# A change to a kernel

A Trainium2 kernel in Tile for eight cores. Each change is traced through the code before it is run; then its result is given, and at the end why.

## The inputs

From the reference program:

~~~python
kernel_name = 'mk_seq_preln_d2_jaxref_r4_8cdb87'
~~~

The reference program's inputs, by name, type and shape, before any split over the cores:

~~~text
L0_attn_hidden_states: bfloat16 [4, 512, 512]
L0_attn_Wi: bfloat16 [512, 512]
L0_attn_Wf: bfloat16 [512, 512]
L0_attn_Wg: bfloat16 [512, 512]
L0_attn_g_norm_weight: bfloat16 [512]
L0_attn_Wo: bfloat16 [512, 512]
L0_ffn_w_gate: bfloat16 [2048, 512]
L0_ffn_w_up: bfloat16 [2048, 512]
L0_ffn_w_down: bfloat16 [512, 2048]
L1_attn_Wqkv: bfloat16 [512, 3072]
L1_attn_Wo: bfloat16 [2048, 512]
L1_ffn_W: bfloat16 [512, 512]
L1_ffn_b: bfloat16 [512]
L1_ffn_lora_A: bfloat16 [8, 16, 512]
L1_ffn_lora_B: bfloat16 [8, 512, 16]
L1_ffn_gate_w: bfloat16 [8, 512]
L1_ffn_gate_b: bfloat16 [8]
~~~

## The kernel

This version passes the check below. Lines that stand in the diff are not repeated here, as marked.

~~~python
# ... lines 1 to 3 stand in the diff
from concourse import mybir
from concourse.libnrt import PhysicalAddress, get_dma_mask_from_physical, logical_to_physical_core_id
BF = mybir.dt.bfloat16
F32 = mybir.dt.float32
U32 = mybir.dt.uint32
ACT = mybir.ActivationFunctionType
ALU = mybir.AluOpType
AX = mybir.AxisListType
NPBF = ml_dtypes.bfloat16
ALL8 = ("core_a", "core_b", "hbm")
def input_shard_spec():
    return {
        "L0_attn_hidden_states": (("core_a", "core_b"), None, None),
        "L0_attn_Wi": ("hbm", None),
        "L0_attn_Wf": ("hbm", None),
        "L0_attn_Wg": ("hbm", None),
        "L0_attn_g_norm_weight": ("hbm",),
        "L0_attn_Wo": (None, "hbm"),
        "L0_ffn_w_gate": (ALL8, None),
        "L0_ffn_w_up": (ALL8, None),
        "L0_ffn_w_down": (None, ALL8),
        "L1_attn_Wo": ("hbm", None),
        "L1_ffn_lora_B": (None, ALL8, None),
    }
def _rope_tables():
    half = 64
    fr = 1.0 / 10000.0 ** (np.arange(0, 128, 2, dtype=np.float32) / 128.0)
    ang = np.arange(512, dtype=np.float32)[:, None] * fr[None, :]
    cos, sin = np.cos(ang).T, np.sin(ang).T
# ... lines 33 to 41 stand in the diff
    pid = nc.partition_id()
    par = pid % 2
    PSUM = bass.MemoryType.PSUM
    identc = nc.inline_tensor(np.eye(128, dtype=NPBF), name="identc")
    maskc = nc.inline_tensor((np.triu(np.ones((128, 128)), 1) * -2.3819763e38).astype(NPBF), name="maskc")
# ... lines 47 to 54 stand in the diff
        def W(tag, shape, dt=BF, bufs=2):
            cnt[0] += 1
            return wk.tile(shape, dt, name=f"{tag}_{cnt[0]}", tag=tag, bufs=bufs)
        def P(tag, shape=(128, 512), dt=F32):
            cnt[0] += 1
            return ps.tile(list(shape), dt, name=f"p{tag}{cnt[0]}", tag=tag, bufs={"t": 2, "s": 4, "m": 2}[tag])
        def PB(tag="t"):
            return P(tag, (128, 8, 128), BF)
        vcopy, acopy = nc.vector.tensor_copy, nc.scalar.copy
        flat = lambda a: a.rearrange("p a b -> p (a b)")
        gA = T("gA", [128, 8, 1024])
        uA = T("uA", [128, 8, 1024])
        dA = T("dA", [128, 8, 1088])
        rsq = T("rsq", [128, 4], F32)
        r0 = [T(f"r0_{j}", [128, 512]) for j in range(2)]
        xf = [T(f"xf{j}", [128, 2, 4, 128]) for j in range(2)]
        r1 = [T(f"r1_{j}", [128, 512]) for j in range(2)]
        oall = nc.dram_tensor("oall", [2, 8, 128, 512], BF)
        shared = [gA[:], uA[:], dA[:], rsq[:], r0[0][:], r0[1][:], xf[0][:], xf[1][:], r1[0][:], r1[1][:], oall[:, :, :, :]]
        xt = T("xt", [128, 4, 512])
        xv = ins["L0_attn_hidden_states"][0].rearrange("(t p) d -> p t d", p=128)
        ident = T("ident", [128, 128])
        nc.sync.dma_start(out=xt[:, 0:2, :], in_=xv[:, 0:2, :])
        nc.scalar.dma_start(out=ident[:], in_=identc[:, :])
        nc.sync.dma_start(out=xt[:, 2:4, :], in_=xv[:, 2:4, :])
        gate_on = [None]
        def after(d):
            if gate_on[0] is not None:
                tc.add_manual_dep(d.ins, gate_on[0], mybir.DependencyInfo(mybir.DependencyClass.Sync, mybir.DependencyReason.DATA),
                                  reason="keeps the DMA engines free for the gather")
        def load(name, n, key, eng=None, tag=None):
            t = T(name, [128, n, ins[key].shape[1]], tag=tag)
            after((eng or nc.sync).dma_start(out=t[:], in_=ins[key].rearrange("(t p) d -> p t d", p=128)))
            return t
        fg = load("fg", 2, "L0_ffn_w_gate", nc.scalar, tag="a3")
        wi = load("wi", 2, "L0_attn_Wi", tag="a1")
        wf = load("wf", 2, "L0_attn_Wf", nc.scalar, tag="a0")
        wg = load("wg", 2, "L0_attn_Wg", tag="a2")
        wo = load("wo", 4, "L0_attn_Wo")
        fu = load("fu", 2, "L0_ffn_w_up", tag="a4")
        fd = load("fd", 4, "L0_ffn_w_down")
        lb = T("lb", [64, 8, 16])
        nc.sync.dma_start(out=lb[:], in_=ins["L1_ffn_lora_B"].rearrange("e o r -> o e r"))
        gwb = T("gwb", [128, 2])
        nc.sync.dma_start(out=gwb[:], in_=ins["L0_attn_g_norm_weight"].rearrange("(b p) -> p b", p=128))
        warm = T("warm", [128, 512], tag="d0")
        act0 = T("act0", [128, 2])
        nc.vector.memset(warm[:], 0.0)
        nc.scalar.activation(act0[:, 0:1], warm[:, 0:1], ACT.Silu)
        nh = T("nh", [128, 4], F32)
        ones = T("ones", [128, 1])
        onesq = T("onesq", [128, 128])
        gbr = T("gbr", [1, 136])
        nc.gpsimd.memset(nh[:], -0.5)
        nc.gpsimd.memset(ones[:], 1.0)
        nc.gpsimd.memset(onesq[:], 1.0)
        nc.gpsimd.memset(gbr[:], 0.0)
        wm = P("m")
        for _ in range(9):
            nc.tensor.matmul(wm[:], warm[:, 0:128], warm[:], start=True, stop=True)
        def TW(src, rows, cols, tag="s"):
            p = PB(tag)
            for c in range(cols):
                for r in range(rows):
                    nc.tensor.transpose(p[:, c * rows + r, :], src[:, r, c * 128:(c + 1) * 128], ident[:])
            return flat(p[:])
        def TX(src):
            p = PB()
            for d in range(4):
                nc.tensor.transpose(p[:, d, :], src[:, d * 128:(d + 1) * 128], ident[:])
            return p[:, 0:4, :]
        def rstd(mv, n):
            ve = W("ve", [128, n], F32)
            rs = W("rs", [128, n], F32)
            nc.vector.tensor_scalar(ve[:], mv[:, :, 1], 1e-5, None, ALU.add)
            nc.gpsimd.tensor_tensor(rs[:], ve[:], nh[:, 0:n], ALU.pow)
            return rs
        def bn(st, mv, t, src):
            nc.vector.bn_stats(st[:, t, :], src)
            nc.vector.bn_aggr(mv[:, t, :], st[:, t, :])
        def center(src, mv, rs, t):
            xn = W("xn", [128, 512], bufs=4)
# ... lines 137 to 143 stand in the diff
                    r = lg % 8
                    pp = logical_to_physical_core_id(lg - r + (r ^ 1), arm.node_id_4, trn_type="TRN2")
                    pa = PhysicalAddress.from_phys(pp)
                    mask_ = get_dma_mask_from_physical(me, pp)
                    for s, dst, src in fn(r % 2):
# ... lines 149 to 155 stand in the diff
            xnT = T("xnT", [128, 4, 512], tag="b")
            w0T = T("w0T", [128, 4, 1024], tag="c")
            wfT, wiT, wgT = (w0T[:, k, :].rearrange("p (a b) -> p a b", a=4) for k in range(3))
            woT = w0T[:, 3, :].rearrange("p (a b) -> p a b", a=2)
            gmine = T("gmine", [128, 1024])
            umine = T("umine", [128, 1024])
# ... lines 162 to 172 stand in the diff
            gather(gA, gmine, 0)
            xn0 = center(xt[:, 0, :], mv01, rs01, 0)
            xn1 = center(xt[:, 1, :], mv01, rs01, 1)
            p = TW(wi, 2, 4)
            acopy(w0T[:, 1, :], p)
            pa0 = TX(xn0)
            pa1 = TX(xn1)
            vcopy(xnT[:, :, 0:128], pa0)
            xn2 = center(xt[:, 2, :], mv23, rs23, 0)
            p = TW(wf, 2, 4)
            acopy(w0T[:, 0, :], p)
            xn3 = center(xt[:, 3, :], mv23, rs23, 1)
            vcopy(xnT[:, :, 128:256], pa1)
            pa2 = TX(xn2)
            pa3 = TX(xn3)
            vcopy(xnT[:, :, 256:384], pa2)
            vcopy(xnT[:, :, 384:512], pa3)
            pwg = TW(wg, 2, 4)
            vcopy(w0T[:, 2, :], pwg)
            gw = T("gw", [128, 2], F32)
            nc.gpsimd.tensor_copy(gw[:], gwb[:])
            def proj(wT, eb, tag):
                m = P(tag)
                for d in range(4):
                    nc.tensor.matmul(m[:], wT[:, d, eb * 128:(eb + 1) * 128], xnT[:, d, :], start=d == 0, stop=d == 3)
                return m
            hT = T("hT", [128, 2, 512])
            sq = T("sq", [128, 2, 512], tag="d0")
            so = T("so", [128, 2, 512], tag="d1")
            th, gate, si, nb, o2 = ([W(n, [128, 512], d) for _ in range(2)] for n, d in
                                    (("th", F32), ("gate", F32), ("si", BF), ("PTs", F32), ("pb", F32)))
            def gates(eb, mf):
                nc.scalar.activation(th[eb][:], mf[:], ACT.Tanh, scale=0.5)
                nc.gpsimd.tensor_scalar(gate[eb][:], th[eb][:], 0.5, 0.5, ALU.mult, ALU.add)
            def scan(eb):
                nc.vector.scalar_tensor_tensor(nb[eb][:], th[eb][:], 1.0, si[eb][:], ALU.subtract, ALU.mult)
                nc.vector.tensor_tensor_scan(o2[eb][:], gate[eb][:], nb[eb][:], 0.0, ALU.mult, ALU.subtract)
            mf0 = proj(wfT, 0, "m")
            gates(0, mf0)
            p = TW(wo, 4, 2)
            vcopy(w0T[:, 3, :], p)
            mi0 = proj(wiT, 0, "m")
            nc.scalar.activation(si[0][:], mi0[:], ACT.Silu)
            p = TW(fu, 2, 4)
            vcopy(umine[:], p)
            mf1 = proj(wfT, 1, "s")
            gates(1, mf1)
            scan(0)
            mi1 = proj(wiT, 1, "s")
            nc.scalar.activation(si[1][:], mi1[:], ACT.Silu)
            nc.scalar.activation(so[:, 0, :], o2[0][:], ACT.Silu, scale=0.5)
            mg0 = proj(wgT, 0, "m")
            scan(1)
            nc.scalar.activation(sq[:, 0, :], mg0[:], ACT.Square)
            mg1 = proj(wgT, 1, "m")
            nc.vector.scalar_tensor_tensor(hT[:, 0, :], mg0[:], gw[:, 0:1], so[:, 0, :], ALU.mult, ALU.mult)
            nc.scalar.activation(sq[:, 1, :], mg1[:], ACT.Square)
            nc.scalar.activation(so[:, 1, :], o2[1][:], ACT.Silu, scale=0.5)
            pfd = TW(fd, 4, 2, "t")
            plb = PB()
            nc.tensor.transpose(plb[:, 0, 0:64], lb[:].rearrange("o e r -> o (e r)"), ident[0:64, 0:64])
            parts0 = [T(f"p0_{j}", [128, 2, 512]) for j in range(2)]
            mo4 = [P("s") for _ in range(4)]
            for t in range(4):
                nc.tensor.matmul(mo4[t][:], hT[:, 0, t * 128:(t + 1) * 128], woT[:, 0, :], start=True, stop=False)
            nc.vector.scalar_tensor_tensor(hT[:, 1, :], mg1[:], gw[:, 1:2], so[:, 1, :], ALU.mult, ALU.mult)
            msq = P("m")
            for t in range(4):
                for eb in range(2):
                    nc.tensor.matmul(msq[:, t:t + 1], sq[:, eb, t * 128:(t + 1) * 128], ones[:], start=eb == 0, stop=eb == 1)
            ssq = T("ssq", [128, 4], F32)
            acopy(ssq[:], msq[:, 0:4])
            for t in range(4):
                nc.tensor.matmul(mo4[t][:], hT[:, 1, t * 128:(t + 1) * 128], woT[:, 1, :], start=False, stop=True)
                (acopy, vcopy)[t % 2](parts0[t // 2][:, t % 2, :], mo4[t][:])
            pair(lambda q: [(1, rsq[:], ssq[:])] + [(2 + j, r0[j][:], parts0[j][:, 1 - q, :]) for j in range(2)])
            vcopy(dmine[:, 0:1024], pfd)
            nc.vector.tensor_scalar(dmine[:, 1024:1088], plb[:, 0, 0:64], 0.5, None, ALU.mult)
            gather(uA, umine, 12)
            tot = T("tot", [128, 2], F32)
            rms = T("rms", [128, 2], F32)
            own2 = lambda a: a[:].rearrange("p (j q) -> p j q", q=2)[:, :, bass.ds(par, 1)].squeeze(2)
            nc.vector.tensor_tensor(tot[:], own2(ssq), own2(rsq), ALU.add)
            nc.vector.tensor_scalar(tot[:], tot[:], 1.0 / 512, 1e-5, ALU.mult, ALU.add)
            nc.gpsimd.tensor_tensor(rms[:], tot[:], nh[:, 0:2], ALU.pow)
            gather(dA, dmine, 13)
            gate_on[0] = cc.last_trigger.ins.name
            s0 = [W("s0", [128, 512]) for _ in range(2)]
            x1 = [T(f"x1b{j}", [128, 512], F32) for j in range(2)]
            for j in range(2):
                nc.vector.tensor_tensor(s0[j][:], parts0[j][:, bass.ds(par, 1), :].squeeze(1), r0[j][:], ALU.add)
            qkv = T("qkv", [128, 4, 1536])
            wq = ins["L1_attn_Wqkv"].rearrange("(t p) c -> p t c", p=128)
# ... lines 266 to 272 stand in the diff
            l1w = load("l1w", 4, "L1_ffn_W", tag="b")
            la = T("la", [128, 512])
# ... lines 275 to 281 stand in the diff
            bb = T("bb", [128, 512])
            after(nc.sync.dma_start(out=bb[:], in_=ins["L1_ffn_b"][:].partition_broadcast(128)))
            x1T = T("x1T", [128, 4, 256])
            st1 = W("st", [128, 2, 6], F32)
            mv1 = [W("mv1", [128, 1, 2], F32) for _ in range(2)]
            def mkx1(j):
                nc.vector.scalar_tensor_tensor(x1[j][:], s0[j][:], rms[:, j:j + 1], xt[:, bass.ds(par + 2 * j, 1), :].squeeze(1),
                                               ALU.mult, ALU.add)
                nc.vector.bn_stats(st1[:, j, :], x1[j][:])
            mkx1(0)
            nc.vector.bn_aggr(mv1[0][:, 0, :], st1[:, 0, :])
            rsa = rstd(mv1[0], 1)
            mkx1(1)
            xa = center(x1[0][:], mv1[0], rsa, 0)
            nc.vector.bn_aggr(mv1[1][:, 0, :], st1[:, 1, :])
            rsb = rstd(mv1[1], 1)
            p = TX(xa)
            acopy(x1T[:, :, 0:128], p)
            xb_ = center(x1[1][:], mv1[1], rsb, 0)
            p = TX(xb_)
            acopy(x1T[:, :, 128:256], p)
            aT = T("aT", [128, 8, 2, 256], tag="c")
            def hidden(src, r, tag):
                m = P(tag, (128, 2, 256))
                for hb in range(2):
                    for d in range(4):
                        c = d * 256 + hb * 128
                        nc.tensor.matmul(m[:, hb, :], src[:, r, c:c + 128], x1T[:, d, :], start=d == 0, stop=d == 3)
                return m
            for r in range(8):
                m = hidden(gA, r, "s")
                nc.scalar.activation(aT[:, r, :, :], m[:], ACT.Silu)
            nc.scalar.activation(act0[:, 1:2], aT[:, 7, 0, 0:1], ACT.Exp)
            for r in range(8):
                m = hidden(uA, r, "s")
                nc.vector.tensor_tensor(aT[:, r, :, :], m[:], aT[:, r, :, :], ALU.mult)
            x2 = [T(f"x2_{j}", [128, 512], F32, tag=f"a{j}") for j in range(2)]
            xo = [T(f"xo{j}", [128, 4, 128]) for j in range(2)]
            l1T = T("l1T", [128, 4, 512])
            lgT = T("lgT", [128, 4, 136])
            def down(j, lo, hi, m):
                for k in range(lo, hi):
                    r, hb = k // 2, k % 2
                    nc.tensor.matmul(m[:], aT[:, r, hb, j * 128:(j + 1) * 128], dA[:, r, hb * 512:(hb + 1) * 512],
                                     start=k == 0, stop=k == 15)
            def ln_a(src):
                st = W("st", [128, 1, 6], F32)
# ... lines 329 to 338 stand in the diff
            mva, rsa = ln_a(x2[0][:])
            md1 = P("m")
            down(1, 0, 11, md1)
            xa = center(x2[0][:], mva, rsa, 0)
            p = TX(xa)
            send_x(0, p)
            down(1, 11, 16, md1)
            nc.vector.tensor_tensor(x2[1][:], md1[:], x1[1][:], ALU.add)
            mvb, rsb = ln_a(x2[1][:])
            def l1_half(h):
                p = PB()
                for c in range(2):
                    for r in range(4):
                        nc.tensor.transpose(p[:, c * 4 + r, :], l1w[:, r, (2 * h + c) * 128:(2 * h + c + 1) * 128], ident[:])
# ... lines 353 to 358 stand in the diff
            V = T("V", [128, 4, 256], tag="d1")
            parts = [T(f"p1_{j}", [128, 2, 512]) for j in range(2)]
            x3 = [T(f"x3b{j}", [128, 512], F32, tag=f"a{2+j}") for j in range(2)]
            def qk(j, u, tag="m"):
                m = P(tag, (128, 2, 256))
                for h in range(2):
                    for d in range(4):
                        c = u * 256 + h * 128
                        nc.tensor.matmul(m[:, h, :], qkv[:, d, c:c + 128], xf[j][:, :, d, :], start=d == 0, stop=d == 3)
# ... lines 368 to 374 stand in the diff
                t2 = W("t2", [128, 512])
                dst = KT[:, :, tok] if u == 4 else QT[:, 2 * u:2 * u + 2, tok]
# ... lines 377 to 458 stand in the diff
                nc.vector.tensor_tensor(xs[j][:], x2[j][:], parts[j][:, bass.ds(par, 1), :].squeeze(1), ALU.add)
            fin = T("fin", [128, 1024], tag="a4")
            def lora(j, last):
                nc.vector.tensor_tensor(x3[j][:], xs[j][:], r1[j][:], ALU.add)
                mv, rs = ln_a(x3[j][:])
                yield
                xb = W("xa", [128, 512], F32)
                nc.gpsimd.tensor_tensor(xb[:], x3[j][:], bb[:], ALU.add)
                xn = center(x3[j][:], mv, rs, 0)
                yield
                p = TX(xn)
                xT = W("x3T", [128, 4, 128])
                acopy(xT[:], p)
                yield
                ml = P("m")
                nc.tensor.matmul(ml[:, 0:136], onesq[0:1, :], gbr[:], start=True, stop=False)
                for d in range(4):
                    nc.tensor.matmul(ml[:, 0:136], xT[:, d, :], lgT[:, d, :], start=False, stop=d == 3)
                if last:
                    lgx = ml
                else:
                    lgx = W("lgx", [128, 136], F32)
                    acopy(lgx[:], ml[:, 0:136])
                mo = P("m") if last else None
                if last:
                    for d in range(4):
                        nc.tensor.matmul(mo[:], xT[:, d, :], l1T[:, d, :], start=d == 0, stop=False)
                yield
                lg = lgx[:, 128:136]
                m8 = W("m8", [128, 8], F32)
                i8 = W("i8", [128, 8], U32)
                nc.vector.max(m8[:], lg)
                nc.vector.max_index(i8[:], m8[:], lg)
                dv = W("dv", [128, 1], F32)
                nc.vector.tensor_tensor(dv[:], m8[:, 0:1], m8[:, 1:2], ALU.subtract)
                tg = W("tg", [128, 1], F32)
                nc.scalar.activation(tg[:], dv[:], ACT.Tanh, scale=0.5)
                if8 = W("if8", [128, 8], F32)
                vcopy(if8[:], i8[:])
                yield
                wa = W("wa", [128, 2, 8], F32)
                for k in range(2):
                    nc.vector.tensor_scalar(wa[:, k, :], iota[:], if8[:, k:k + 1], None, ALU.is_equal)
                sm = W("sm", [128, 2, 8], F32)
                nc.vector.tensor_tensor(sm[:, 0, :], wa[:, 0, :], wa[:, 1, :], ALU.add)
                nc.vector.tensor_tensor(sm[:, 1, :], wa[:, 0, :], wa[:, 1, :], ALU.subtract)
                yield
                ww = W("ww", [128, 8], F32)
                nc.vector.scalar_tensor_tensor(ww[:], sm[:, 1, :], tg[:], sm[:, 0, :], ALU.mult, ALU.add)
                gx = W("gx", [128, 128])
                nc.vector.tensor_tensor(gx[:].rearrange("p (e r) -> p e r", e=8), lgx[:, 0:128].rearrange("p (e r) -> p e r", e=8),
                                        ww[:].unsqueeze(2).to_broadcast([128, 8, 16]), ALU.mult)
                yield
                p = PB()
                nc.tensor.transpose(p[:, 0, :], gx[:], ident[:])
                gxT = W("gxT", [128, 128])
                vcopy(gxT[:], p[:, 0, :])
                yield
                if not last:
                    mo = P("m")
                    for d in range(4):
                        nc.tensor.matmul(mo[:], xT[:, d, :], l1T[:, d, :], start=d == 0, stop=False)
                nc.tensor.matmul(mo[:], gxT[:], dA[:, :, 1024:1088], start=False, stop=True)
                nc.vector.tensor_tensor(fin[:, j * 512:(j + 1) * 512], mo[:], xb[:], ALU.add)
                send_out(j)
                yield
            def send_out(j):
                for arm in tc.SwitchCoreId([mybir.EngineType.Pool, mybir.EngineType.SP], n=128):
                    me = int(arm)
                    lg = arm.logical
                    r = lg % 8
                    if r:
                        pp = logical_to_physical_core_id(lg - r, arm.node_id_4, trn_type="TRN2")
                        pa = PhysicalAddress.from_phys(pp)
                        mask_ = get_dma_mask_from_physical(me, pp)
                        cc.remote_dma(oall[j, r, :, :], fin[:, j * 512:(j + 1) * 512], remote_sem=cc.sems[8 + 2 * j + r % 2],
                                      pid=pa.pnc, routing_id=pa.rid, dma_engine_mask=mask_)
                    else:
                        cnt_ = [0, 0]
                        for q in range(1, 8):
                            pq = logical_to_physical_core_id(lg + q, arm.node_id_4, trn_type="TRN2")
                            cnt_[q % 2] += bin(get_dma_mask_from_physical(pq, me)).count("1")
                        nc.sync.dma_start(out=out[0, j * 256:j * 256 + 128, :], in_=fin[:, j * 512:(j + 1) * 512])
                        ev = oall[j, 2:8, :, :].rearrange("(b q) p d -> q b p d", q=2)[0]
                        od = oall[j, :, :, :].rearrange("(b q) p d -> q b p d", q=2)[1]
                        cc.wait_inc(cc.sems[8 + 2 * j], cnt_[0], acquire=[ev])
# ... lines 545 to 581 stand in the diff
                    nc.tensor.transpose(p[:, d, :], la[:, d * 128:(d + 1) * 128], ident[:])
# ... lines 583 to 635 stand in the diff
                pass
~~~

## The check

Each version is built for the chip and then run in the instruction-level simulator with its race detector on. The run must end, and the outputs must be finite and agree with the reference within bounds. A version can fail by a data race, a semaphore race, a deadlock, NaN or inf, wrong values, a read of memory that it has not written, or a refusal by the build. The simulator fills memory that was never written with NaN and refuses most reads of bytes that still belong to an earlier tile. Tile gives a tile its slot at its first write; tiles of one tag take their slots in the order in which the code first writes them, while other ready work may be reordered; a deadlock over slots is found when the kernel is built. The race detector takes semaphore waits and drains, with what follows from them, as order. Queue order serves between TensorE's matmuls and transposes, except in the row-tile case below; on another engine it does not order a compute instruction's write after an earlier compute instruction's read, whatever the distance. It also counts as data races, when nothing orders them, two engines on one PSUM bank and 32-partition quadrant, reads included; two matmuls from different row tiles of one tiling mode into one bank and quadrant; and two Pool instructions in which different Q7 cores both read or both write the same 16 partitions, the cores being counted from each operand's start partition. A wait on an engine's compute instruction covers its earlier compute instructions. Most reads of SBUF or PSUM bytes last written under another tensor's name are refused, padding included.

## Change 1, to the kernel above

~~~diff
--- before.py
+++ after.py
@@ -1,3 +1,4 @@
+from contextlib import ExitStack
 import ml_dtypes
 import numpy as np
 import concourse.bass as bass
@@ -33,9 +34,9 @@
     c = np.concatenate([cos, cos], 0)
     s = np.concatenate([sin, -sin], 0)
     sc = 128.0 ** -0.5
-    t = np.stack([c * sc, s * sc, c, s], 1)
-    t = t.reshape(128, 4, 2, 1, 256)
-    return np.ascontiguousarray(t.reshape(128, 4 * 512)).astype(NPBF)
+    t = np.stack([c * sc, s * sc, c, s, -s * sc, -s], 1)
+    t = t.reshape(128, 6, 2, 1, 256)
+    return np.ascontiguousarray(t.reshape(128, 6 * 512)).astype(NPBF)
 def kernel(tc, ins, outs):
     nc = tc.nc
     out = outs[0]
@@ -47,8 +48,9 @@
     ropec = nc.inline_tensor(_rope_tables(), name="ropec")
     iotac = nc.inline_tensor(np.tile(np.arange(8, dtype=np.float32), (128, 1)), name="iotac")
     with tc.tile_pool(name="sb", bufs=1) as sb, tc.tile_pool(name="wk", bufs=2) as wk, \
-            tc.tile_pool(name="ps", bufs=1, space=PSUM) as ps, \
-            tc.manual_schedule(engines={mybir.EngineType.PE, mybir.EngineType.Activation, mybir.EngineType.DVE, mybir.EngineType.Pool}):
+            tc.tile_pool(name="ps", bufs=1, space=PSUM) as ps, ExitStack() as manual:
+        manual.enter_context(tc.manual_schedule(engines={mybir.EngineType.PE, mybir.EngineType.Activation,
+                                                         mybir.EngineType.DVE, mybir.EngineType.Pool}))
         def T(name, shape, dt=BF, tag=None):
             return sb.tile(shape, dt, name=name, **({"tag": tag, "bufs": 1} if tag else {}))
         cnt = [0]
@@ -137,7 +139,7 @@
             nc.vector.tensor_scalar(xn[:], src, mv[:, t, 0:1], rs[:, t:t + 1], ALU.subtract, ALU.mult)
             return xn
         with tc.collective(replica_groups=[list(range(8))], shared_outs=shared, sems=14) as cc:
-            def pair(fn):
+            def pair(fn, ns=None):
                 for arm in tc.SwitchCoreId([mybir.EngineType.Pool], n=128):
                     me = int(arm)
                     lg = arm.logical
@@ -149,7 +151,7 @@
                         cc.remote_dma(dst, src, remote_sem=cc.sems[s], pid=pa.pnc, routing_id=pa.rid, dma_engine_mask=mask_)
                 n = bin(mask_).count("1")
                 for s, dst, src in fn(0):
-                    cc.wait_inc(cc.sems[s], n, acquire=[dst])
+                    cc.wait_inc(cc.sems[s], n, acquire=[dst], expected_ns=ns)
             def gather(dst, src, s):
                 inc = cc.remote_dma_broadcast_einops(dst[:], src[:], remote_sem=cc.sems[s], repeat="R p f -> S p R f")
                 cc.wait_inc(cc.sems[s], inc, acquire=[dst[:]])
@@ -162,11 +164,15 @@
             dmine = T("dmine", [128, 1088])
             st01, st23 = (W("st", [128, 2, 6], F32) for _ in range(2))
             mv01, mv23 = (W("mv", [128, 2, 2], F32) for _ in range(2))
-            bn(st01, mv01, 0, xt[:, 0, :])
-            bn(st01, mv01, 1, xt[:, 1, :])
+            nc.vector.bn_stats(st01[:, 0, :], xt[:, 0, :])
+            nc.vector.bn_stats(st01[:, 1, :], xt[:, 1, :])
+            nc.vector.bn_stats(st23[:, 0, :], xt[:, 2, :])
+            nc.vector.bn_aggr(mv01[:, 0, :], st01[:, 0, :])
+            nc.vector.bn_aggr(mv01[:, 1, :], st01[:, 1, :])
+            nc.vector.bn_stats(st23[:, 1, :], xt[:, 3, :])
             rs01 = rstd(mv01, 2)
-            bn(st23, mv23, 0, xt[:, 2, :])
-            bn(st23, mv23, 1, xt[:, 3, :])
+            nc.vector.bn_aggr(mv23[:, 0, :], st23[:, 0, :])
+            nc.vector.bn_aggr(mv23[:, 1, :], st23[:, 1, :])
             rs23 = rstd(mv23, 2)
             p = TW(fg, 2, 4)
             acopy(gmine[:], p)
@@ -266,7 +272,7 @@
             after(nc.sync.dma_start(out=qkv[:, :, 1024:1280], in_=wq[:, :, bass.ds(par * 256 + 2048, 256)]))
             after(nc.sync.dma_start(out=qkv[:, :, 0:1024], in_=wq[:, :, bass.ds(par * 1024, 1024)]))
             after(nc.sync.dma_start(out=qkv[:, :, 1280:1536], in_=wq[:, :, bass.ds(par * 256 + 2560, 256)]))
-            rope = T("rope", [128, 4, 2, 256])
+            rope = T("rope", [128, 6, 2, 256])
             after(nc.sync.dma_start(out=rope[:].rearrange("p a b c -> p (a b c)"), in_=ropec[:, :]))
             mask = T("mask", [128, 128])
             after(nc.sync.dma_start(out=mask[:], in_=maskc[:, :]))
@@ -275,7 +281,6 @@
             after(nc.sync.dma_start(out=la[:], in_=ins["L1_ffn_lora_A"].rearrange("e r d -> (e r) d")))
             gtw = T("gtw", [8, 512])
             after(nc.sync.dma_start(out=gtw[:], in_=ins["L1_ffn_gate_w"][:, :]))
-            woA = load("woA", 8, "L1_attn_Wo")
             iota = T("iota", [128, 8], F32)
             after(nc.sync.dma_start(out=iota[:], in_=iotac[:, :]))
             after(nc.sync.dma_start(out=gbr[:, 128:136], in_=ins["L1_ffn_gate_b"][:].partition_broadcast(1)))
@@ -329,10 +334,10 @@
                 mv = W("mv1", [128, 1, 2], F32)
                 bn(st, mv, 0, src)
                 return mv, rstd(mv, 1)
-            def send_x(j, p):
+            def send_x(j, p, ns=None):
                 vcopy(xo[j][:], p)
                 acopy(xf[j][:, bass.ds(par, 1), :, :].squeeze(1), p)
-                pair(lambda q: [(4 + j, xf[j][:, q, :, :], xo[j][:])])
+                pair(lambda q: [(4 + j, xf[j][:, q, :, :], xo[j][:])], ns)
             md0 = P("m")
             down(0, 0, 16, md0)
             nc.vector.tensor_tensor(x2[0][:], md0[:], x1[0][:], ALU.add)
@@ -353,6 +358,9 @@
                 acopy(flat(l1T[:, 2 * h:2 * h + 2, :]), flat(p[:]))
             l1_half(0)
             xb_ = center(x2[1][:], mvb, rsb, 0)
+            manual.close()
+            woA = uA[:, :, 0:512]
+            nc.sync.dma_start(out=woA, in_=ins["L1_attn_Wo"].rearrange("(t p) d -> p t d", p=128))
             QT = gA[:, :, 0:512]
             aoT = gA[:, :, 512:1024]
             KT = T("KT", [128, 2, 512], tag="d0")
@@ -368,7 +376,7 @@
                 raw = W("raw", [128, 512], bufs=3)
                 acopy(raw[:], flat(m[:]))
                 return raw
-            def rope_(j, u, raw, pool):
+            def rope_(j, u, raw, pool, swap):
                 k = 2 if u == 4 else 0
                 tok = slice(256 * j, 256 * j + 256)
                 t1 = W("t1", [128, 512])
@@ -377,82 +385,84 @@
                 r3, a3, b3 = (z[:].rearrange("p (a b) -> p a b", a=2) for z in (raw, t1, t2))
                 tb = lambda lo, hi, kk: rope[lo:hi, kk, j, :].unsqueeze(1).to_broadcast([hi - lo, 2, 256])
                 (nc.gpsimd if pool else nc.vector).tensor_tensor(a3, r3, tb(0, 128, k), ALU.mult)
-                nc.vector.tensor_tensor(b3[0:64], r3[64:128], tb(64, 128, k + 1), ALU.mult)
-                nc.vector.tensor_tensor(b3[64:128], r3[0:64], tb(0, 64, k + 1), ALU.mult)
-                return dst, a3, b3
-            def rope_end(z):
-                nc.vector.tensor_tensor(z[0], z[1], z[2], ALU.add)
+                if swap:
+                    sw = W("sw", [128, 512])
+                    nc.sync.dma_start(out=sw[0:64, :], in_=raw[64:128, :])
+                    nc.sync.dma_start(out=sw[64:128, :], in_=raw[0:64, :])
+                    nc.vector.tensor_tensor(b3, sw[:].rearrange("p (a b) -> p a b", a=2), tb(0, 128, 4 if u < 4 else 5), ALU.mult)
+                else:
+                    nc.vector.tensor_tensor(b3[0:64], r3[64:128], tb(64, 128, k + 1), ALU.mult)
+                    nc.vector.tensor_tensor(b3[64:128], r3[0:64], tb(0, 64, k + 1), ALU.mult)
+                nc.vector.tensor_tensor(dst, a3, b3, ALU.add)
             def vproj(j, tag="m"):
                 m = P(tag, (128, 2, 256))
                 for q in range(2):
                     for d in range(4):
                         nc.tensor.matmul(m[:, q, :], xf[j][:, q, d, :], qkv[:, d, 1280:1536], start=d == 0, stop=d == 3)
                 acopy(V[:, 2 * j:2 * j + 2, :], m[:])
-            units = [(qt, g) for qt in range(4) for g in range(2)]
+            units = [(0, (0, 1)), (1, (0, 1)), (2, (0,)), (2, (1,)), (3, (0,)), (3, (1,))]
             HPB = (4, 2, 1, 1)
-            stt = {}
-            def S_mm(i):
-                qt, g = units[i]
+            un = [None] * 6
+            def scores(i, gs=None):
+                qt, groups = units[i]
                 K = (qt + 1) * 128
                 n = HPB[qt]
-                ms = []
-                for h0 in range(0, 4, n):
-                    m = P("s", (128, n, K))
-                    for hh in range(n):
-                        h = 4 * g + h0 + hh
-                        nc.tensor.matmul(m[:, hh, :], QT[:, h, qt * 128:(qt + 1) * 128], KT[:, g, 0:K], start=True, stop=False)
-                        nc.tensor.matmul(m[:, hh, qt * 128:K], ident[:], mask[:], start=False, stop=True)
-                    ms.append((h0, m))
-                d = dict(ms=ms, pb=W("pb", [128, 4, 512], bufs=2), nm=W("nm", [128, 4], F32), su=W("su", [128, 4], F32),
-                         rl=W("rl", [128, 4], F32), dg=W("dg", [128, 4, 128]), PT=W("PTs", [128, 4, 4, 128]))
-                stt[i] = d
-            def S_max(i, b):
-                d = stt[i]
-                if b < len(d["ms"]):
-                    h0, m = d["ms"][b]
-                    nc.vector.tensor_reduce(d["nm"][:, h0:h0 + m.shape[1]], m[:], AX.X, ALU.max, negate=True)
-            def S_exp(i, b):
-                d = stt[i]
-                K = (units[i][0] + 1) * 128
-                if b < len(d["ms"]):
-                    h0, m = d["ms"][b]
-                    for hh in range(h0, h0 + m.shape[1]):
-                        nc.scalar.activation(d["pb"][:, hh, 0:K], m[:, hh - h0, :], ACT.Exp, bias=d["nm"][:, hh:hh + 1],
-                                             scale=1.0, accum_out=d["su"][:, hh:hh + 1])
-            def S_norm(i):
-                d = stt[i]
-                nc.vector.reciprocal(d["rl"][:], d["su"][:])
-                nc.gpsimd.tensor_tensor(d["dg"][:], ident[:].unsqueeze(1).to_broadcast([128, 4, 128]),
-                                        d["rl"][:].unsqueeze(2).to_broadcast([128, 4, 128]), ALU.mult)
-            def P_t(i, half, eng):
-                d = stt[i]
-                nk = units[i][0] + 1
-                k0, kn = 2 * half, min(2, nk - 2 * half)
-                if kn > 0:
-                    p = PB()
-                    for kk in range(kn):
-                        for hh in range(4):
-                            nc.tensor.transpose(p[:, kk * 4 + hh, :], d["pb"][:, hh, (k0 + kk) * 128:(k0 + kk + 1) * 128], ident[:])
-                    eng(d["PT"][:, k0:k0 + kn, :, :].rearrange("p a b c -> p (a b c)"), flat(p[:, 0:kn * 4, :]))
-            def O_mm(i):
-                d = stt[i]
-                qt, g = units[i]
-                m = P("m")
-                for kt in range(qt + 1):
-                    nc.tensor.matmul(m[:], V[:, kt, g * 128:(g + 1) * 128], flat(d["PT"][:, kt, :, :]), start=kt == 0, stop=kt == qt)
-                mr = P("m")
-                nc.tensor.matmul(mr[:], onesq[:], flat(d["dg"][:]), start=True, stop=True)
-                rb = W("rb", [128, 512])
-                acopy(rb[:], mr[:])
-                nc.vector.tensor_tensor(aoT[:, 4 * g:4 * g + 4, qt * 128:(qt + 1) * 128], m[:].rearrange("p (a b) -> p a b", a=4),
-                                        rb[:].rearrange("p (a b) -> p a b", a=4), ALU.mult)
+                if un[i] is None:
+                    un[i] = {}
+                for g in gs or groups:
+                    pb = W("pb", [128, 4, 512], bufs=2) if qt >= 2 else W("pbs", [128, 4, 256], bufs=2)
+                    nm, su, rl = (W(t, [128, 4], F32, bufs=4) for t in ("nm", "su", "rl"))
+                    dg = W("dg", [128, 4, 128], bufs=3)
+                    for h0 in range(0, 4, n):
+                        m = P("s", (128, n, K))
+                        for hh in range(n):
+                            h = 4 * g + h0 + hh
+                            nc.tensor.matmul(m[:, hh, :], QT[:, h, qt * 128:(qt + 1) * 128], KT[:, g, 0:K], start=True, stop=False)
+                            nc.tensor.matmul(m[:, hh, qt * 128:K], ident[:], mask[:], start=False, stop=True)
+                        nc.vector.tensor_reduce(nm[:, h0:h0 + n], m[:], AX.X, ALU.max, negate=True)
+                        for hh in range(h0, h0 + n):
+                            nc.scalar.activation(pb[:, hh, 0:K], m[:, hh - h0, :], ACT.Exp, bias=nm[:, hh:hh + 1],
+                                                 scale=1.0, accum_out=su[:, hh:hh + 1])
+                    nc.vector.reciprocal(rl[:], su[:])
+                    nc.gpsimd.tensor_tensor(dg[:], ident[:].unsqueeze(1).to_broadcast([128, 4, 128]),
+                                            rl[:].unsqueeze(2).to_broadcast([128, 4, 128]), ALU.mult)
+                    un[i][g] = [pb, dg, None]
+            ev = [0]
+            def trans(i):
+                qt, groups = units[i]
+                nk = qt + 1
+                for g in groups:
+                    pb = un[i][g][0]
+                    PTs = W("PTs", [128, 4, 4, 128], bufs=2) if qt >= 2 else W("PTq", [128, 2, 4, 128], bufs=2)
+                    un[i][g][2] = PTs
+                    for k0 in range(0, nk, 2):
+                        kn = min(2, nk - k0)
+                        p = PB()
+                        for kk in range(kn):
+                            for hh in range(4):
+                                nc.tensor.transpose(p[:, kk * 4 + hh, :], pb[:, hh, (k0 + kk) * 128:(k0 + kk + 1) * 128], ident[:])
+                        ev[0] += 1
+                        (acopy if k0 else vcopy)(PTs[:, k0:k0 + kn, :, :].rearrange("p a b c -> p (a b c)"), flat(p[:, 0:kn * 4, :]))
+            def values(i):
+                qt, groups = units[i]
+                for g in groups:
+                    pb, dg, PTs = un[i][g]
+                    m = P("m")
+                    for kt in range(qt + 1):
+                        nc.tensor.matmul(m[:], V[:, kt, g * 128:(g + 1) * 128], flat(PTs[:, kt, :, :]), start=kt == 0, stop=kt == qt)
+                    mr = P("t")
+                    nc.tensor.matmul(mr[:], onesq[:], flat(dg[:]), start=True, stop=True)
+                    rb = W("rb", [128, 512])
+                    acopy(rb[:], mr[:])
+                    nc.vector.tensor_tensor(aoT[:, 4 * g:4 * g + 4, qt * 128:(qt + 1) * 128], m[:].rearrange("p (a b) -> p a b", a=4),
+                                            rb[:].rearrange("p (a b) -> p a b", a=4), ALU.mult)
             def wout(qt):
                 m = P("m")
                 for h in range(8):
                     nc.tensor.matmul(m[:], aoT[:, h, qt * 128:(qt + 1) * 128], woA[:, h, :], start=h == 0, stop=h == 7)
                 acopy(parts[qt // 2][:, qt % 2, :], m[:])
             def swap1(j):
-                pair(lambda q: [(6 + j, r1[j][:], parts[j][:, 1 - q, :])])
+                pair(lambda q: [(6 + j, r1[j][:], parts[j][:, 1 - q, :])], 1500)
             xs = [None, None]
             def x3_own(j):
                 xs[j] = W("xa", [128, 512], F32)
@@ -545,37 +555,6 @@
                         nc.sync.dma_start(out=out[1:4, 256 * j:256 * j + 128, :], in_=ev)
                         cc.wait_inc(cc.sems[9 + 2 * j], cnt_[1], acquire=[od])
                         nc.sync.dma_start(out=out[:, 256 * j + 128:256 * j + 256, :], in_=od)
-            raw = qk(0, 4)
-            zK = rope_(0, 4, raw, False)
-            rope_end(zK)
-            p = TX(xb_)
-            send_x(1, p)
-            raw = qk(0, 0, "s")
-            z0 = rope_(0, 0, raw, False)
-            rope_end(z0)
-            raw = qk(0, 1, "s")
-            z1 = rope_(0, 1, raw, True)
-            vproj(0)
-            raw = qk(0, 2, "s")
-            rope_end(z1)
-            z2 = rope_(0, 2, raw, False)
-            rope_end(z2)
-            raw = qk(0, 3, "s")
-            z3 = rope_(0, 3, raw, True)
-            S_mm(0)
-            S_max(0, 0)
-            S_exp(0, 0)
-            rope_end(z3)
-            S_mm(1)
-            S_norm(0)
-            rz = {}
-            def fqk(j, u, pool):
-                def f():
-                    raw = qk(j, u)
-                    rz[u] = rope_(j, u, raw, pool)
-                return f
-            def frope(u):
-                return lambda: rope_end(rz[u])
             def l1_rest():
                 p = PB()
                 for d in range(4):
@@ -583,53 +562,48 @@
                     nc.tensor.transpose(p[:, 4 + d, 0:8], gtw[:, d * 128:(d + 1) * 128], ident[0:8, 0:8])
                 acopy(lgT[:, :, 0:128], p[:, 0:4, :])
                 acopy(lgT[:, :, 128:136], p[:, 4:8, 0:8])
-            gen = [None]
-            def go():
-                if gen[0] is not None:
-                    next(gen[0], None)
-            def step(i, f1=(), f2=(), f3=(), f4=()):
-                nxt = i + 1 < len(units)
-                if nxt:
-                    S_max(i + 1, 0)
-                    S_exp(i + 1, 0)
-                for f in f1:
-                    f()
-                P_t(i, 0, vcopy)
-                if nxt:
-                    S_max(i + 1, 1)
-                    S_exp(i + 1, 1)
-                for f in f2:
-                    f()
-                P_t(i, 1, acopy)
-                if nxt:
-                    S_max(i + 1, 2)
-                    S_exp(i + 1, 2)
-                    S_max(i + 1, 3)
-                for f in f3:
-                    f()
-                O_mm(i)
-                if nxt:
-                    S_exp(i + 1, 3)
-                    S_norm(i + 1)
-                if units[i][1]:
-                    wout(units[i][0])
-                for f in f4:
-                    f()
-                if i + 2 < len(units):
-                    S_mm(i + 2)
-            step(0, [fqk(1, 4, False)], [fqk(1, 0, True)], [frope(4), lambda: vproj(1)], [])
-            step(1, [frope(0), fqk(1, 1, True)], [fqk(1, 2, True)], [frope(1)], [lambda: l1_half(1)])
-            step(2, [fqk(1, 3, True), frope(2)], [], [l1_rest], [frope(3)])
-            step(3)
+            p = TX(xb_)
+            send_x(1, p, 1500)
+            for u, tag, pool, swap in ((4, "m", False, False), (0, "s", False, False), (1, "s", True, False), (2, "m", True, True),
+                                       (3, "m", True, True)):
+                raw = qk(0, u, tag)
+                rope_(0, u, raw, pool, swap)
+                if u == 1:
+                    vproj(0, "s")
+                    scores(0, (0,))
+            scores(0, (1,))
+            scores(1)
+            trans(0)
+            for u in (4, 0, 1, 2, 3):
+                raw = qk(1, u, "m")
+                rope_(1, u, raw, True, True)
+                if u == 0:
+                    vproj(1)
+                    values(0)
+            trans(1)
+            scores(2)
+            values(1)
+            wout(0)
+            wout(1)
             swap1(0)
             x3_own(0)
-            step(4)
-            gen[0] = lora(0, False)
-            step(5, [go], [go], [go], [go])
-            step(6, [go], [go], [go], [go])
-            step(7, [go], [go], [], [])
-            for _ in range(9):
-                go()
+            trans(2)
+            scores(3)
+            l1_half(1)
+            l1_rest()
+            values(2)
+            trans(3)
+            scores(4)
+            values(3)
+            for _ in lora(0, False):
+                pass
+            wout(2)
+            trans(4)
+            scores(5)
+            values(4)
+            trans(5)
+            values(5)
+            wout(3)
             swap1(1)
             x3_own(1)
             for _ in lora(1, True):
~~~

### Trace

1. Hunks in order.
- Imports: `ExitStack`.
- Rope table: 4 to 6 rows. `rope` becomes [128, 6, 2, 256].
- `manual_schedule` is entered through `manual` and closed after `xb_ = center(x2[1]...)`.
- `pair` and `send_x` gain `ns`, passed as `expected_ns`.
- The opening `bn` calls are split and interleaved over `st01/st23/mv01/mv23`.
- `woA` is no longer a tile but `uA[:, :, 0:512]`, loaded on SP.
- `rope_` gains `swap`, with tile `sw` and two DMAs.
- Attention uses six `units`, tags `pbs`, `PTq`, `pb`, `PTs`, `dg` (3), `nm/su/rl` (4); `mr` moves to PSUM tag "t".
- The tail order is rewritten; `lora(0, False)` is drained in one go.

2. Rope values. `s` is [sin, -sin] by halves. The plain branch gives b[0:64] = raw[64:128] * (-sin), because `tb(64, 128, k + 1)` reads the lower half of s; it gives b[64:128] = raw[0:64] * sin. With swap, sw[0:64] holds raw[64:128] and is multiplied by row 4 or 5 at partitions 0:64, which is -sin. At 64:128 the row is -(-sin) = sin. Row 4 carries `sc` for u < 4; row 5 does not, for K (u = 4). The two branches agree. 6*512 columns match `rope[:].rearrange(...)`.

3. Operand rules in the rope. The plain branch reads both SBUF inputs from partition 64, then both from 0, so the quadrants agree. The swap multiply starts everything at 0. The two `sw` DMAs each fill 64 partitions, and a read of all 128 follows both. SBUF to SBUF on SP is an ordinary DMA. `raw` (3 slots) is held until the DMAs finish; Tile tracks that dependency.

4. Statistics. `st01` and `st23` take both "st" slots, in first-write order st01 then st23. Each `bn_aggr` follows its own `bn_stats`: mv01[0] from st01[0], mv23[1] from st23[1]. `rstd(mv01, 2)` comes after both mv01 writes. Values are unchanged.

5. `woA` on top of `uA`. Who else touches these bytes? `gather(uA, umine, 12)` writes them from all cores, and its `cc.wait_inc(cc.sems[s], inc, acquire=[dst[:]])` stands for the whole increment. The `hidden(uA, r, "s")` matmuls come behind that wait. The Wo DMA is traced after those matmuls, a tracked write after read on the same tensor. No other gather goes into uA. The write and the later reads `woA[:, h, :]` are under uA's name. Shape [128, 8, 512] equals the former `load("woA", 8, ...)` for the 512 columns of the output. The load comes before every `wout`. That closes it.

6. SBUF space. Added: rope 2048, pbs 2*2048, PTq 2*2048, sw 2*1024, dg 1024, nm/su/rl 192 at 32-byte padding; 13504 in all. Removed: woA 8192. Growth is 5312, so the total is needed.
 - Shared tiles: gA 16384, uA 16384, dA 17408, rsq 32, r0 2048, xf 4096, r1 2048: 58400.
 - xt 4096, ident 256, a0 to a4 10240, wo and fd 4096, lb 256, gwb 32, d0 and d1 4096: 81472.
 - act0, nh, ones 96, onesq 256, gbr 288, b 4096, c 8192, gmine/umine/dmine 6272: 100672.
 - gw 32, hT 2048, parts0 4096, ssq/tot/rms 96, x1 4096, qkv 12288, rope 6144: 129472.
 - mask 256, la, gtw and bb 3072, iota 32, x1T 2048, xo 2048, l1T 4096, lgT 1088, parts 4096: 146208.
 - wk: th, gate 8192, si 2048, PTs and pb 16384, st/mv/mv1/ve/rs 384, xn 4096, s0 2048, raw 3072, t1/t2 4096: 40320.
 - sw 2048, pbs 4096, nm/su/rl 384, dg 3072, PTq 4096, rb 2048, xa 4096, x3T 2048, lgx 1088, small router tiles 640, gx and gxT 1024: 64960.
 Total 211168. The Trainium skill's SBUF page gives 224 KiB less 16 KiB of descriptor scratch, 212992. It fits with 1824 bytes left.

7. PSUM. t 2 + s 4 + m 2 = 8 banks, unchanged. `mr = P("t")` is 512 fp32, one bank. Score tiles: n*K = 4*128, 2*256, 1*384, 1*512, each within a bank. Each head's two matmuls finish before the next head's `start=True`, so no open group loses its bits.

8. Can slots deadlock? `scores(0)` fills both `pbs` slots, and `scores(1)` stands before `trans(0)`, which frees them.
 - Does `trans(0)` need anything from `scores(1)`? It needs pbs of unit 0, two "t" banks, and two fresh `PTq`. All earlier "t" users (`TX(xb_)` and before) are finished independently.
 - The manual order is already closed by `manual.close()`, so ready transposes may go ahead on TensorE while the Exp of unit 1 lacks a slot. `scores(1)` holds at most four "s" banks, which `trans(0)` does not use.

9. `dg`, 3 slots: u0g0, u0g1, u1g0; u1g1 needs `values(0)`. That stands later, behind `qk(1, 4)`, `qk(1, 0)` and `vproj(1)` on "m". Those need xf[1], rope and ACT copies, never u1g1's dg. The Pool multiplies for the rope may be issued before the blocked dg. Unit 2 then takes u0g1's slot, unit 3 u1g0's after `values(1)`. `nm/su/rl`: four sets cover units 0 and 1; the fifth reuses a finished one. `pb` and `PTs` alternate over two slots with `trans` and `values` of the older unit already traced. No cycle appears.

10. Data flow of the tail. `scores(0, (0,))` at u = 1 reads heads 0 to 3, written by u = 0 and 1. Group 1 follows u = 3. Units 0 and 1 use tokens below 256 only. `values(0)` reads V[0], present. `wout(2)` follows `values(2)` and `values(3)`; `wout(3)` follows 4 and 5. `swap1(0)` follows wout 0 and 1; `swap1(1)` follows wout 2 and 3. `xs[0]` and `xb` use the two "xa" slots; `xs[1]` gets the first after `lora(0)` reads it.

11. Cross-core waits. `send_out(0)` makes core 0's SP wait for the others' first half, which needs only `swap1(0)`, not core 0's later `swap1(1)`. Semaphores 4 to 11 keep their single use. Whether automatic order could put a `wait_inc` before its own send is builder behaviour not printed; no printed line makes it so. `expected_ns` also belongs to the unseen builder.

12. Forecast: no fault was met. The riskiest new access is the Wo load over uA, closed by the gather's full-count wait and the tracked `hidden(uA, ...)` reads. The remaining doubt is the slot order of `pbs` and `dg` and the 1824 spare bytes. A pass is expected.

Verdict before the run: it passes the check (chance of passing: 77 in 100).

### Result

The version passed the check.

## Why change 1 passed

A near version was refused by the build:

~~~text
ValueError: Not enough space for pool "wk" with 63.4375 kb per partition, max_allocated=0 in MemoryType.SB. There was 57.0625 kb per partition left
Pool allocated at kernel.py:59
~~~

From that version to this one:

~~~diff
--- before.py
+++ after.py
@@ -282,5 +282,4 @@
             gtw = T("gtw", [8, 512])
             after(nc.sync.dma_start(out=gtw[:], in_=ins["L1_ffn_gate_w"][:, :]))
-            woA = load("woA", 8, "L1_attn_Wo")
             iota = T("iota", [128, 8], F32)
             after(nc.sync.dma_start(out=iota[:], in_=iotac[:, :]))
@@ -361,4 +360,6 @@
             xb_ = center(x2[1][:], mvb, rsb, 0)
             manual.close()
+            woA = uA[:, :, 0:512]
+            nc.sync.dma_start(out=woA, in_=ins["L1_attn_Wo"].rearrange("(t p) d -> p t d", p=128))
             QT = gA[:, :, 0:512]
             aoT = gA[:, :, 512:1024]
~~~

The change adds wk buffers `sw`, `pbs` and `PTq`, deepens `dg`, `nm`, `su` and `rl`, and widens `rope` to [128, 6, 2, 256]. SBUF is where it could most easily have broken.

The near version, which keeps `woA = load("woA", 8, "L1_attn_Wo")`, was refused. Its wk pool needs 63.4375 KiB per partition (64,960 bytes) and 57.0625 KiB (58,432) were left, so it is 6,528 bytes short.

That `woA` tile takes 8 × 512 × 2 = 8,192 bytes. Without it 66,624 bytes are left, and wk fits with 1,664 to spare. The message gives the rule: a pool larger than the space left is refused.

The saving is sound because `woA = uA[:, :, 0:512]` writes under uA's name and after the last use of its old contents. The only printed gather into those bytes is `gather(uA, umine, 12)`. Its `cc.wait_inc(cc.sems[s], inc, acquire=[dst[:]])` executes nothing itself. It makes this core's later accesses of uA wait for the full count, and so the `hidden(uA, r, "s")` matmuls. The Wo load is a later write to the same tensor, which Tile orders after those reads. Every `wout` reads `woA` after the load.

On a chip. No chip run of this version is shown, and a pass in the simulator leaves that open.

The trace in hindsight. Steps 5 and 6 decided it: the alias over uA, and the space sum. Step 6's wk part is a running sum, 40320 and then 64960; it is right, and 64960 equals the message's 63.4375 KiB exactly. False in step 6 is "It fits with 1824 bytes left": the message gives 58,432 + 8,192 − 64,960 = 1,664, so 160 bytes lie outside the printed sum. Step 12 repeats the figure. The result settles the doubts over the `pbs` and `dg` slots and the spare bytes. Step 11 left the placing of `wait_inc` to the unseen builder; it holds no engine, so it cannot block a send by its place.

To carry over. When a change adds work buffers and pays for them by aliasing a dead gather destination, add up the pool in bytes against the space left. Then check that the new write goes under the same tensor, after the gather's acquire and the last read of the old data.
